# A change to a kernel

A Trainium2 kernel in raw Bass. Each change is traced through the code before it is run; then its result is given, and at the end why.

## The inputs

From the reference program:

~~~python
kernel_name = 'mk_decoder_preln_d4_seqx_r8_30cd80'
~~~

The reference program's inputs, by name, type and shape:

~~~text
x: float32 [8, 128, 256]
ctx_2048: float32 [8, 128, 256]
mask_BxS2_if1: int32 [8, 128]
mask_BxS2_bk0: bool [8, 128]
L0_attn_Wu: float32 [256, 256]
L0_attn_bu: float32 [256]
L0_attn_Wv: float32 [256, 256]
L0_attn_bv: float32 [256]
L0_attn_Wg1: float32 [64, 256]
L0_attn_bg1: float32 [64]
L0_attn_Wg2: float32 [256, 64]
L0_attn_bg2: float32 [256]
L0_attn_conv_w: float32 [256, 1, 3]
L0_attn_conv_b: float32 [256]
L0_xattn_w: float32 [256]
L0_xattn_u: float32 [256]
L0_ffn_router_w: float32 [32, 256]
L0_ffn_gate_w: float32 [32, 96, 256]
L0_ffn_up_w: float32 [32, 96, 256]
L0_ffn_down_w: float32 [32, 256, 96]
L1_attn_Wq: float32 [256, 256]
L1_attn_Wk: float32 [256, 64]
L1_attn_Wv: float32 [256, 64]
L1_attn_Wo: float32 [256, 256]
L1_xattn_wq: float32 [256, 2048]
L1_xattn_wk: float32 [256, 512]
L1_xattn_wv: float32 [256, 512]
L1_xattn_wo: float32 [2048, 256]
L1_xattn_wk_ctx: float32 [256, 512]
L1_xattn_wv_ctx: float32 [256, 512]
L1_xattn_q_norm_w: float32 [128]
L1_xattn_k_norm_w: float32 [128]
L1_ffn_gate_w: float32 [256, 8]
L1_ffn_gate_b: float32 [8]
L1_ffn_expert_w: float32 [8, 256, 256]
L1_ffn_expert_b: float32 [8, 256]
L2_attn_W_in: float32 [256, 1288]
L2_attn_conv_w: float32 [768, 4]
L2_attn_conv_b: float32 [768]
L2_attn_dt_bias: float32 [8]
L2_attn_A_log: float32 [8]
L2_attn_D_param: float32 [8]
L2_attn_norm_w: float32 [512]
L2_attn_W_out: float32 [512, 256]
L2_xattn_w_q: float32 [256, 256]
L2_xattn_w_k: float32 [64, 256]
L2_xattn_w_v: float32 [64, 256]
L2_xattn_w_o: float32 [256, 256]
L2_xattn_b_o: float32 [256]
L2_ffn_w_gate: float32 [1024, 256]
L2_ffn_w_up: float32 [1024, 256]
L2_ffn_w_down: float32 [256, 1024]
L3_attn_in_proj_w: float32 [2112, 256]
L3_attn_conv1d_weight: float32 [1536, 1, 4]
L3_attn_conv1d_bias: float32 [1536]
L3_attn_z_bias: float32 [512]
L3_attn_D: float32 [64]
L3_attn_out_proj_w: float32 [256, 512]
L3_ffn_Wr: float32 [16, 256]
L3_ffn_br: float32 [16]
L3_ffn_W1: float32 [1024, 256]
L3_ffn_W2: float32 [256, 1024]
~~~

## The kernel

This version passes the check below. Parts that the changes do not touch are left out, as marked.

~~~python
from contextlib import ExitStack
import numpy as np
import concourse.bass as bass
from concourse import mybir
P = 128
NB = 8
D = 256
N = NB * P
G = 512
BANKS = 8
NEG = -1e30
LOW, IMM = -3.0e38, -3.3e38
# ... lines 13 to 17 left out
CST = dict(ident=128, tri=128, strict=128, ones=128, causal=128, cos1=128, sin1=128,
# ... lines 19 to 26 left out
W_L1F = dict(gate=16, e=4096)
W_L2A = dict(inp=2 * 1288, out=1024)
W_L2X = dict(q=512, k=512, v=128, o=512)
W_L2F = dict(gate=2048, up=2048, down=2048)
# ... lines 31 to 55 left out
def plans():
# ... lines 57 to 59 left out
    guv = [[(k, rc, g) for g in range(2) for k in ("gate", "u", "v")] for rc in range(2)]
# ... lines 61 to 69 left out
    for m in range(CHUNKS):
        l += [(k, m, g) for g in range(2) for k in ("gate", "up")]
# ... lines 72 to 113 left out
    for what, b in quantised_order():
        if what == "in":
            l += [(k, b, h) for h in range(2) for k in ("gate", "up")]
# ... lines 117 to 207 left out
def build(nc, a, out):
    plan = plans()
    job_of, bank_of, use_of = banks(plan)
    with ExitStack() as ctx:
# ... lines 212 to 217 left out
        cst_t, vec_t = sb("cst", ncst), sb("vec", nvec)
# ... lines 219 to 228 left out
        PS = ctx.enter_context(nc.psum_tensor("PS", [P, BANKS * G], F32))
        def cst(name, p0=0, p1=P):
            return cst_t[p0:p1, slice(*cst_at[name])]
# ... lines 232 to 260 left out
            def next(self):
                self.taken += 1
                return self.taken
        act_to_pe, dve_to_pe = Handoff("act_to_pe"), Handoff("dve_to_pe")
        act_to_dve, dve_to_act = Handoff("act_to_dve"), Handoff("dve_to_act")
# ... lines 266 to 299 left out
        dve_step, dve_last = stepper("dve_own")
        act_step, act_last = stepper("act_own")
        def bank(j, rows=P, cols=G):
            return PS[0:rows, bank_of[j] * G:bank_of[j] * G + cols]
        def full(j):
            return bank_full[bank_of[j]], use_of[j] + 1
# ... lines 306 to 309 left out
        def r3(ap, b):
            return ap.rearrange("p (a b) -> p a b", b=b)
        def xt(c, lo, hi, T=None):
# ... lines 313 to 315 left out
        def W(arena, sizes, name, lo=0, hi=None, p1=P, base=0):
# ... lines 317 to 319 left out
        def wk(lo, n, p0=0, p1=P):
            return work[p0:p1, lo:lo + n]
        def wkb(lo, n, p0=0, p1=P):
# ... lines 323 to 509 left out
        def _(pool):
# ... lines 511 to 528 left out
            for part in range(3):
# ... lines 530 to 532 left out
                nc.gpsimd.tensor_copy(r3(pick[lo:lo + 32, :], 32), cst("ident", lo, lo + 32)[:, lo:lo + 32].unsqueeze(2).to_broadcast([32, 32, 32])).then_inc(pick_ready, 1)
# ... lines 534 to 573 left out
            def turn(q, cos, sin):
                h = lambda ap, lo: ap[lo:lo + 64]
                t = r3(pool_rot, P)
                bc = lambda ap, lo, n: ap[lo:lo + n, :].unsqueeze(1).to_broadcast([n, 4, P])
# ... lines 578 to 616 left out
            nc.gpsimd.tensor_copy(r3(decay_left(0, 8)[0:64, :], 64), cst("ident", 0, 64)[:, 0:64].unsqueeze(1).to_broadcast([64, 16, 64])).then_inc(decay_rows, 1)
            pool.wait_ge(decay_rows, 1)
            nc.gpsimd.tensor_scalar(decay_left(0, 8)[64:96, :].rearrange("p (u f z) -> p u f z", f=2, z=64),
                                    by_half.unsqueeze(1).unsqueeze(3).to_broadcast([32, 8, 2, 64]), -1.0, None, ALU.mult).then_inc(decay_rows, 1)
# ... lines 621 to 630 left out
            for i, n in enumerate(("gate", "up", "down")):
# ... lines 632 to 696 left out
            for slot in (0, 4):
                nc.gpsimd.tensor_copy(decay_right(slot, 4)[64:96, :].rearrange("p (u h z) -> p u h z", h=8, z=64),
                                      by_head.unsqueeze(1).unsqueeze(3).to_broadcast([32, 4, 8, 64])).then_inc(decay_rows, 1)
                pool.wait_ge(decay_rows, 3 + slot // 4)
            nc.gpsimd.tensor_copy(r3(by_channel, 8), identb[0:64, 0:64].unsqueeze(2).to_broadcast([64, 64, 8])).then_inc(by_channel_ready, 1)
            pool.wait_ge(steps_ready, 1)
            for g in range(2):
# ... lines 704 to 707 left out
                nc.gpsimd.tensor_tensor(r3(rx, 64), r3(rx, 64), vec("D3").unsqueeze(1).to_broadcast([P, 4, 64]), ALU.mult).then_inc(skip_rates, 1)
# ... lines 709 to 711 left out
                def scale_x(i):
                    for c in range(4):
                        x8 = l3a_x(i).rearrange("p (a c w) -> p a c w", c=4, w=32)[:, :, c, c * 8:c * 8 + 8]
                        by = lambda per_head: per_head[:, i * 64:(i + 1) * 64].rearrange("p (a c) -> p a c", c=4)[:, :, c].unsqueeze(2)
                        nc.gpsimd.tensor_tensor(l3a_xa(i).rearrange("p (a c w) -> p a c w", c=4, w=8)[:, :, c, :], x8[0:64],
                                                by(to_end).to_broadcast([64, 16, 8]), ALU.mult).then_inc(x_scaled, 1)
                        nc.gpsimd.tensor_tensor(wk(i * G, G).rearrange("p (a c w) -> p a c w", c=4, w=8)[:, :, c, :], x8,
                                                by(rx).to_broadcast([P, 16, 8]), ALU.mult).then_inc(x_scaled, 1)
                for i in range(3):
                    scale_x(i)
                for u in range(0, 32, 2):
# ... lines 723 to 728 left out
                    nc.gpsimd.tensor_tensor(r3(l3a_g(u), 64), r3(l3a_g(u), 64), shared.unsqueeze(1).to_broadcast([P, 8, 64]), ALU.mult).then_inc(even_scores, 1)
# ... lines 730 to 732 left out
        def _(pe):
# ... lines 734 to 787 left out
            def heads(layer, wo, pad):
                kbd = r3(wk(0, 8 * N), N)
                for key in heads_plan(SUMS_AT if layer == "l2x" else None):
# ... lines 791 to 798 left out
                    if key[0] == "s":
# ... lines 800 to 806 left out
                        for u, o in zip(units, os):
# ... lines 808 to 810 left out
                            else:
                                mm(r3(o, P), identb[:, :], pad[:, b * P:(b + 1) * P].unsqueeze(1).to_broadcast([P, 4, P]), True, False)
# ... lines 813 to 865 left out
            for rc in range(2):
# ... lines 867 to 869 left out
                for g in range(2):
                    o = begin("l0a", "gate", rc, g)
# ... lines 872 to 924 left out
            for m in range(CHUNKS + 1):
                if m < CHUNKS:
# ... lines 927 to 929 left out
                    for g in range(2):
                        for i, n in enumerate(("gate", "up")):
# ... lines 932 to 1165 left out
            for what, b in quantised_order():
                if what == "qt":
                    quantised_transposes("l2f", 1)
                if what == "in":
                    g, t = b // 4, b % 4 * P
                    for h in range(2):
                        for i, n in enumerate(("gate", "up")):
# ... lines 1173 to 1204 left out
            def running_sums():
                pe.wait_ge(steps_ready, 1)
                sums = [begin("l3a", "cum", half) for half in range(2)]
                for half, o in enumerate(sums):
                    lo = 64 * half
                    for b in range(NB):
                        ins = nc.tensor.matmul(o[0:64, b * 64:b * 64 + 64], wk(14336 + b * 64, 64, lo, lo + 64), cst("tri", lo, lo + 64)[:, lo:lo + 64],
# ... lines 1212 to 1383 left out
        def _(act):
# ... lines 1385 to 1411 left out
            for rc in range(2):
                if rc == 1:
                    evac("l0a", "ctx", CT, (0, 1))
                for g in range(2):
                    j = J("l0a", "gate", rc, g)
                    act.wait_ge(*full(j))
                    f(wk(1024 + rc * N + g * G, G), bank(j), ACT.Sigmoid, bias=vec("bg2", rc)).then_inc(*act_step(act_to_dve))
# ... lines 1419 to 1423 left out
            f(sm(140, 4), sm(128, 4), ACT.Exp).then_inc(*act_step(act_to_dve))
            for c in range(2):
                kp, ek, _, e = l0x_tiles(c)
                act.wait_ge(dve_to_act.sem, dve_to_act.next())
                f(ek, kp, ACT.Exp).then_inc(*act_step(act_to_dve))
                f(e, kp, ACT.Exp, bias=sm(134 + c, 1)).then_inc(*act_step(act_to_dve))
# ... lines 1430 to 1465 left out
            f(wk(4096, 256), wk(4096, 256), ACT.Exp).then_inc(*act_step(act_to_dve))
            for m in range(CHUNKS):
                for g in range(2):
                    j = J("l0f", "gate", m, g)
# ... lines 1470 to 1510 left out
            def heads(layer):
                for key in heads_plan(SUMS_AT if layer == "l2x" else None):
# ... lines 1513 to 1522 left out
                    if layer == "l2x" and key[0] == "s" and key[1] in (3, 9, 15):
# ... lines 1524 to 1527 left out
                        f(WB[:, 9216:9216 + 2048], W(WB, W_L2F, ("gate", "up", "down")[i]), ACT.Abs, accum_out=sm(128 + i, 1)).then_inc(weight_sums, 1)
# ... lines 1529 to 1565 left out
            for t in range(-4, 34):
                w, r = t // 4 + 1, t % 4
                if 0 <= t < 32:
                    for s_ in range(2):
# ... lines 1570 to 1573 left out
                        for i in range(2):
                            q = 2 * s_ + i
                            f(l1x_p(t)[:, q * D:(q + 1) * D], bank(j)[:, i * D:(i + 1) * D], ACT.Exp,
                              bias=sm(704 + (t % 4) * 16 + 4 + q, 1), scale=sm(640 + (t // 4 % 4) * 16 + r * 4 + q, 1),
                              accum_out=sm(704 + (t % 4) * 16 + 8 + q, 1)).then_inc(*act_step(*([act_to_dve] if i == 1 else [])))
                        act.wait_ge(*act_last())
                        act.sem_inc(bank_free[bank_of[j]], 1)
                if w < 8:
                    if r == 0:
# ... lines 1583 to 1589 left out
                        f(l1x_sq(0), bank(j), ACT.Square).then_inc(*act_step(act_to_dve if turned_by_dve(w, "k") else to_turn))
# ... lines 1591 to 1598 left out
                    for hh in queries_at(w, r):
# ... lines 1600 to 1604 left out
                        f(l1x_sq(1 + hh), bank(j), ACT.Square).then_inc(*act_step(act_to_dve if turned_by_dve(w, hh) else to_turn))
# ... lines 1606 to 1635 left out
            for n in range(32):
# ... lines 1637 to 1639 left out
                for i in range(2):
                    f(t[:, i * D:(i + 1) * D], t[:, i * D:(i + 1) * D], ACT.Relu,
                      scale=wk(5376, 64)[:, (2 * bp + i) * 8 + e:(2 * bp + i) * 8 + e + 1]).then_inc(*act_step(*([act_to_dve] if i else [])))
# ... lines 1643 to 1646 left out
            def own_tap(j, dst, tap, bias):
                act.wait_ge(*full(j))
                f(dst, bank(j), ACT.Identity, scale=tap, bias=bias).then_inc(*act_step(act_to_dve))
            def softplus(lo, n, rates=None):
# ... lines 1651 to 1655 left out
                if rates is not None:
                    f(sm(128, 8), rates, ACT.Exp).then_inc(*act_step(act_to_dve))
                f(wk(lo + n, n), wk(lo + n, n), ACT.Ln, bias=vec("one")).then_inc(*act_step(act_to_dve))
# ... lines 1659 to 1710 left out
            def gates(b):
                for h in range(2):
                    j = J("l2f", "gate", b, h)
# ... lines 1714 to 1718 left out
                    f(l2f_gate(b)[:, h * G:(h + 1) * G], bank(j), ACT.Silu, scale=sm(184 + b, 1)).then_inc(*act_step(act_to_dve))
# ... lines 1720 to 1758 left out
            act.wait_ge(hidden_scales.sem, 2)
            f(h4, h4, ACT.Identity, scale=sm(168 + 4, 1), bias=plus_magic).then_inc(*act_step())
            act.wait_ge(*act_last())
            f(wkb(14336, 8192)[:, 4 * 1024:5 * 1024], h4, ACT.Identity, bias=less_magic).then_inc(*act_step(whole_by_act))
            whole(5)
            hidden_evac(4)
            whole(6)
            whole(7)
            hidden_evac(6)
            def split_sums(part):
                for half in range(2):
                    j = J("l3a", "cum", half)
                    if part < 2:
                        act.wait_ge(cum_sums, 2 * part + half + 1)
                    else:
                        act.wait_ge(*full(j))
                    f(cum_part(part)[:, :, half, :], r3(bank(j, 64), 64), ACT.Copy, scale=-1.0).then_inc(cum_parts, 1)
                    if part == 2:
                        act.wait_ge(cum_parts, 5 + half)
                        act.sem_inc(bank_free[bank_of[j]], 1)
            def own(cc, g):
                own_tap(J("l3a", "c", cc, g), wk(cc * G, G), vec("cw3", cc * 4 + 3), vec("cb3", cc))
            def silu(cc):
                act.wait_ge(dve_to_act.sem, dve_to_act.next())
                t = wk(cc * G, G)
                f(t, t, ACT.Silu).then_inc(*act_step(*([act_to_pe] if cc in (3, 11) else [])))
            def gate(cc, g):
                j = J("l3a", "z", 4 * g + cc)
                act.wait_ge(*full(j))
                f(wk(8192 + cc * G, G), bank(j), ACT.Silu, bias=vec("z_bias", cc)).then_inc(*act_step(j))
            ln("l3a")
            softplus_in, softplus_out = wk(13312, 512), wk(13824, 512)
            act.wait_ge(dve_to_act.sem, dve_to_act.next())
            f(softplus_out, softplus_in, ACT.Abs).then_inc(*act_step())
            act.wait_ge(*act_last())
            f(softplus_out, softplus_out, ACT.Exp, scale=-1.0).then_inc(*act_step())
            act.wait_ge(*act_last())
            own(0, 0)
            f(softplus_out, softplus_out, ACT.Ln, bias=vec("one")).then_inc(*act_step(act_to_dve))
            for g in range(2):
                for cc in range(1 if g == 0 else 0, 5):
                    own(cc, g)
                if g == 0:
                    split_sums(0)
                own(5, g)
                if g == 0:
                    split_sums(1)
                own(6, g)
                if g == 0:
                    split_sums(2)
                own(7, g)
                if g:
                    act.wait_ge(*freed(J("l3a", "ya", 0, 7)))
                j = J("l3a", "ea", g)
                act.wait_ge(*full(j))
                f(to_end, bank(j, 64, 256), ACT.Exp).then_inc(*act_step(j))
                for half in range(2):
                    j = J("l3a", "eb", g, half)
                    act.wait_ge(*full(j))
                    f(from_half.rearrange("p (i c w) -> p c i w", i=4, c=4)[:, 2 * half:2 * half + 2], bank(j).rearrange("p (c i w) -> p c i w", c=2, i=4),
                      ACT.Exp, scale=-1.0).then_inc(*act_step(j))
                for cc in range(4):
                    silu(cc)
                own(8, g)
                silu(4)
                own(9, g)
                if g == 0:
                    act.wait_ge(windows_zero, 6)
                for i in range(4):
                    j = J("l3a", "x", 4 * g + i)
                    act.wait_ge(*full(j))
                    for c in range(4):
                        f(l3a_x(i).rearrange("p (a c w) -> p a c w", c=4, w=32)[:, :, c, c * 8:c * 8 + 8],
                          bank(j).rearrange("p (a c w) -> p a c w", c=4, w=8)[:, :, c, :], ACT.Copy).then_inc(*act_step(*([j] if c == 3 else [])))
                    act.wait_ge(*act_last())
                    act.sem_inc(windows_filled, 1)
                    if i % 2:
                        silu(5 + i // 2)
                        if i == 1:
                            own(10, g)
# ... lines 1839 to 1850 stand in the diff
                            act.wait_ge(*full(j))
                            if i >= 2:
                                act.wait_ge(*full(J("l3a", "ya", g, 2 * i - 3)))
                            f(r3(l3a_cbo(i, par), 64), r3(bank(j, 64), P)[:, :, 64:P], ACT.Copy).then_inc(*act_step(act_to_dve))
                    j = J("l3a", "seg", g, u)
                    act.wait_ge(*full(j))
                    if u % 2:
                        f(bank(j), bank(j), ACT.Exp).then_inc(*act_step(act_to_dve))
                        continue
                    if u >= 8:
                        act.wait_ge(*full(J("l3a", "ya", g, (u - 8) // 4)))
                        act.wait_ge(*full(J("l3a", "yb", g, (u - 8) // 4)))
                    elif g == 0 and u == 4:
                        for i in range(2):
                            act.wait_ge(cum_parked[i], 48)
                        act.wait_ge(late_parts, 48)
                    f(l3a_g(u), bank(j), ACT.Exp).then_inc(*act_step(j))
            ln("l3x")
            for g in range(2):
                act.wait_ge(dve_to_act.sem, dve_to_act.next())
                f(wk(g * G, G), wk(g * G, G), ACT.Exp, scale=1.0 / 16).then_inc(*act_step(act_to_dve))
                act.wait_ge(*act_last())
                act.sem_inc(act_to_pe.sem, act_to_pe.give())
            for g in range(2):
                j = J("l3x", "t", g)
                act.wait_ge(*full(j))
                f(wk(1024 + g * G, G), bank(j), ACT.Copy).then_inc(*act_step(j))
            for g in range(2):
                normalise(g)
                evac("l3f", "ln", XT, (0,), (g,))
            evac_logits("l3f", "r")
            act.wait_ge(dve_to_act.sem, dve_to_act.next())
            f(wk(4096, 128), wk(4096, 128), ACT.Exp).then_inc(*act_step(act_to_dve))
            for k, (m, g) in enumerate(hidden_order()):
                j = J("l3f", "h", m, g)
                act.wait_ge(*full(j))
                f(wk(m * N + g * G, G), bank(j), ACT.Gelu).then_inc(*act_step(act_to_dve))
                act.wait_ge(*act_last())
                act.sem_inc(bank_free[bank_of[j]], 1)
                if k == 5:
                    j = J("l3f", "mt")
                    act.wait_ge(*full(j))
                    f(wkb(8256, 1024, 0, 16), bank(j, 16).bitcast(BF16), ACT.Copy).then_inc(*act_step(j))
        @block.vector
        def _(dve):
            v = nc.vector
            J = lambda *k: job_of[k]
            def stats(*blocks):
                dve.wait_ge(*dve_last())
                for b in blocks:
                    v.bn_stats(sm(b * 6, 6), X[:, b * D:(b + 1) * D]).then_inc(*dve_step())
                dve.wait_ge(*dve_last())
                for b in blocks:
                    v.bn_aggr(sm(64 + b * 2, 2), sm(b * 6, 6)).then_inc(*dve_step(*([dve_to_pool] if b % 4 == 3 else [])))
            def roots(g, *to):
                mean = r3(sm(64 + 8 * g, 8), 2)[:, :, 0]
                dve.wait_ge(pool_to_dve.sem, pool_to_dve.next())
                v.scalar_tensor_tensor(sm(80 + 4 * g, 4), mean, -1.0, sm(88 + 4 * g, 4), ALU.mult, ALU.mult).then_inc(*dve_step(*to))
            def normalise(b, *to):
                v.tensor_scalar(XN[:, b * D:(b + 1) * D], X[:, b * D:(b + 1) * D],
                                sm(64 + 2 * b, 1), sm(88 + b, 1), ALU.subtract, ALU.mult).then_inc(*dve_step(*to))
            def normalise_half(g):
                roots(g, dve_to_act)
                normalise(4 * g, dve_to_pe)
                normalise(4 * g + 2, dve_to_pe)
            def evac_half(layer, g):
                j = J(layer, "ln", g, 1)
                dve.wait_ge(*full(j))
                v.tensor_copy(xt(1, g * G, (g + 1) * G), bank(j)).then_inc(*dve_step(j))
            def ln(layer):
                for g in range(2):
                    normalise_half(g)
                for g in range(2):
                    evac_half(layer, g)
                dve.wait_ge(*dve_last())
            def residual(layer):
                for bp in range(4):
                    j = J(layer, "o", bp)
                    dve.wait_ge(*full(j))
                    x2 = X[:, bp * G:(bp + 1) * G]
# ... lines 1931 to 1972 left out
            for rc in range(2):
                for g in range(2):
                    gt = wk(1024 + rc * N + g * G, G)
                    ug, vg, cs = wk(3072, G), wk(3584, G), wk(4096, G)
                    dve.wait_ge(act_to_dve.sem, act_to_dve.next())
# ... lines 1978 to 2002 left out
            for c in range(2):
                kp, _, _, _ = l0x_tiles(c)
                v.scalar_tensor_tensor(b3(kp), sm(160, P).unsqueeze(1).to_broadcast([P, NB, P]), sm(132 + c, 1),
                                       b3(xt(c, 0, N)), ALU.mult, ALU.add).then_inc(*dve_step(dve_to_act))
            dve.wait_ge(act_to_dve.sem, act_to_dve.next())
# ... lines 2008 to 2010 left out
            for c in range(2):
# ... lines 2012 to 2015 left out
                dve.wait_ge(act_to_dve.sem, act_to_dve.next())
# ... lines 2017 to 2023 left out
                dve.wait_ge(act_to_dve.sem, act_to_dve.next())
# ... lines 2025 to 2048 left out
            def softmax_top(j, n, k, wt, bias=None):
# ... lines 2050 to 2053 left out
                v.tensor_tensor(r3(lg, n), r3(bank(j, P, NB * n), n),
                                sm(96, NB).unsqueeze(2).to_broadcast([P, NB, n]), ALU.subtract).then_inc(*dve_step(dve_to_act))
# ... lines 2056 to 2058 left out
                dve.wait_ge(act_to_dve.sem, act_to_dve.next())
# ... lines 2060 to 2078 left out
            v.tensor_tensor(r3(wt, NE), r3(wt, NE), sm(104, NB).unsqueeze(2).to_broadcast([P, NB, NE]), ALU.mult).then_inc(*dve_step())
# ... lines 2080 to 2088 left out
            for m in range(CHUNKS):
# ... lines 2090 to 2092 left out
                for g in range(2):
                    lo = g * G
                    dve.wait_ge(*freed(J("l0f", "gate", m, g)))
# ... lines 2096 to 2152 left out
            def products(b):
                for h in range(2):
                    dve.wait_ge(act_to_dve.sem, act_to_dve.next())
                    dve.sem_inc(bank_free[bank_of[J("l2f", "gate", b, h)]], 1)
# ... lines 2157 to 2176 left out
            def inverse_of(x):
# ... lines 2178 to 2185 left out
                v.tensor_copy(r3(inverse_spread(x), 8), inverse.unsqueeze(2).to_broadcast([P, 16, 8])).then_inc(inverse_sums, 1)
# ... lines 2187 to 2255 left out
            tb = lambda ap: ap.unsqueeze(1).to_broadcast([P, 4, P])
            for g in range(2):
# ... lines 2258 to 2260 left out
                v.tensor_tensor(r3(l1a_k(g), P), r3(bank(j, 64), P), cst("cos1", 0, 64).unsqueeze(1).to_broadcast([64, 4, P]), ALU.mult).then_inc(*dve_step())
                v.tensor_tensor(r3(t[0:64, :], P), r3(bank(j)[64:128, :], P), cst("sin1", 64, 128).unsqueeze(1).to_broadcast([64, 4, P]), ALU.mult).then_inc(*dve_step(j))
# ... lines 2263 to 2286 left out
            def rotate(q, cos, sin):
                h = lambda ap, lo: ap[lo:lo + 64]
                t = r3(rot, P)
                bc = lambda ap, lo: ap[lo:lo + 64, :].unsqueeze(1).to_broadcast([64, 4, P])
# ... lines 2291 to 2297 left out
            def first_turn(r):
                kk = l1x_k(0, 1)
                if r == 0:
                    dve.wait_ge(act_to_dve.sem, act_to_dve.next())
                    rotate(kk, kcos, ksin)
                    for hh in range(2):
                        dve.wait_ge(act_to_dve.sem, act_to_dve.next())
# ... lines 2305 to 2312 left out
            for t in range(-3, 36):
# ... lines 2314 to 2336 left out
                if 0 <= t < 32:
                    dve.wait_ge(act_to_dve.sem, act_to_dve.next())
                    dve.wait_ge(act_to_dve.sem, act_to_dve.next())
# ... lines 2340 to 2358 left out
            v.tensor_tensor(r3(vals, width)[:, :, 0:8], r3(bank(j, P, 256), 32)[:, :, 0:8],
                            vec("gate_b").unsqueeze(1).to_broadcast([P, NB, 8]), ALU.add).then_inc(*dve_step(j))
# ... lines 2361 to 2365 left out
            for n in range(32 + 2):
                if n < 32:
# ... lines 2368 to 2370 left out
                    v.tensor_tensor(r3(wk((n % 4) * G, G), D), r3(bank(j), D),
                                    expert_b[:, e * D:(e + 1) * D].unsqueeze(1).to_broadcast([P, 2, D]), ALU.add).then_inc(*dve_step(dve_to_act))
# ... lines 2373 to 2376 left out
                if n >= 2:
                    m = n - 2
                    bp = m // 16 * 2 + m % 2
                    dve.wait_ge(act_to_dve.sem, act_to_dve.next())
# ... lines 2381 to 2393 left out
            def conv(j, dst, taps):
                dve.wait_ge(*full(j))
                dve.wait_ge(act_to_dve.sem, act_to_dve.next())
# ... lines 2397 to 2402 left out
            b8 = lambda ap, m: ap.unsqueeze(2).to_broadcast([P, ap.shape[1], m])
# ... lines 2404 to 2406 left out
            for g in range(2):
                for cc in range(6):
                    if (g, cc) == (1, 2):
                        j = J("l2a", "rt")
                        dve.wait_ge(*full(j))
                        v.tensor_tensor(r3(raw, 8), r3(bank(j, P, 256), 32)[:, :, 24:32], vec("dt_bias").unsqueeze(1).to_broadcast([P, NB, 8]), ALU.add).then_inc(*dve_step(j))
# ... lines 2413 to 2420 left out
            for what in ("rates", "logarithm"):
                dve.wait_ge(act_to_dve.sem, act_to_dve.next())
            v.scalar_tensor_tensor(dt, raw, 0.0, wk(14400, 64), ALU.max, ALU.add).then_inc(*dve_step())
            dve.wait_ge(*dve_last())
            v.scalar_tensor_tensor(r3(am, 8), r3(dt, 8), -1.0, sm(128, 8).unsqueeze(1).to_broadcast([P, NB, 8]), ALU.mult, ALU.mult).then_inc(*dve_step())
            dve.wait_ge(*dve_last())
            for b in range(NB + 5):
                if b < NB:
                    if b >= 2:
                        dve.wait_ge(*full(J("l2a", "seg", b - 2, 1)))
                    v.tensor_tensor(r3(XN[:, (b % 2) * 1024:(b % 2 + 1) * 1024], P), b8(am[:, b * 8:(b + 1) * 8], P),
                                    cst("tri").unsqueeze(1).to_broadcast([P, 8, P]), ALU.mult).then_inc(*dve_step(decay_steps))
                if 1 <= b <= NB:
# ... lines 2434 to 2440 left out
                    v.tensor_tensor(cbm, bank(j, P, P), cst("tri"), ALU.mult).then_inc(*dve_step(j))
# ... lines 2442 to 2447 left out
                    v.tensor_tensor(r3(e_, P), r3(e_, P), cbm.unsqueeze(1).to_broadcast([P, 8, P]), ALU.mult).then_inc(*dve_step(decayed_scores))
# ... lines 2449 to 2466 left out
            v.tensor_tensor(r3(X[:, :], D), r3(X[:, :], D), vec("b_o").unsqueeze(1).to_broadcast([P, NB, D]), ALU.add).then_inc(*dve_step())
            dve.wait_ge(*dve_last())
            for g in range(2):
                j = J("l2x", "mask", g)
                dve.wait_ge(*full(j))
                v.tensor_tensor(r3(masks[:, g * G:(g + 1) * G], P), r3(bank(j), P), cst("causal").unsqueeze(1).to_broadcast([P, 4, P]),
# ... lines 2473 to 2481 left out
                maxima(b)
            products(4)
            hidden_factors(0)
            products(5)
            maxima(4)
            products(6)
            maxima(5)
            products(7)
            maxima(6)
            maxima(7)
            hidden_evac(1)
            scaled_residual("l2f", 0, 200)
            hidden_factors(1)
            hidden_evac(3)
            scaled_residual("l2f", 1, 200)
            scaled_residual("l2f", 2, 200)
            scaled_residual("l2f", 3, 200)
            hidden_evac(5)
            scaled_residual("l2f", 4, 200)
            hidden_evac(7)
            for b in range(5, NB):
                scaled_residual("l2f", b, 200)
            dve.wait_ge(*dve_last())
            ln("l3a")
            raw, dt, rx = wk(13312, 512), wk(14336, 512), wk(14848, 512)
            def later_tokens(slot):
                v.tensor_scalar(r3(decay_right(slot, 4)[0:64, :], 64), cst("strict", 0, 64)[:, 0:64].unsqueeze(1).to_broadcast([64, 32, 64]),
                                NEG, None, ALU.mult).then_inc(masked_rows, 1)
            later_tokens(0)
            j = J("l3a", "dt")
            dve.wait_ge(*full(j))
            v.tensor_copy(raw, bank(j)).then_inc(*dve_step(dve_to_act))
            dve.wait_ge(*dve_last())
            dve.sem_inc(bank_free[bank_of[j]], 1)
            dve.wait_ge(*dve_last())
            later_tokens(4)
            conv(J("l3a", "c", 0, 0), wk(0, G), ("cw3", 0))
            dve.wait_ge(act_to_dve.sem, act_to_dve.next())
            v.scalar_tensor_tensor(rx, raw, 0.0, wk(13824, 512), ALU.max, ALU.add).then_inc(*dve_step())
            dve.wait_ge(*dve_last())
            v.tensor_scalar(dt, rx, -1.0, None, ALU.mult).then_inc(*dve_step())
            dve.wait_ge(*dve_last())
            dve.sem_inc(steps_ready, 1)
            for g in range(2):
                def inverse_steps(half):
                    lo = 256 * half
                    v.reciprocal(rx[:, lo:lo + 256], rx[:, lo:lo + 256]).then_inc(steps_inverse, 1)
                for cc in range(1 if g == 0 else 2, 12):
                    conv(J("l3a", "c", cc, g), wk(cc * G, G), ("cw3", cc * 4))
                    if (g, cc) == (0, 6):
                        inverse_steps(0)
                def scores(u):
                    j = J("l3a", "seg", g, u)
                    dve.wait_ge(act_to_dve.sem, act_to_dve.next())
                    if u >= 8:
                        dve.wait_ge(*full(J("l3a", "ya", g, (u - 8) // 4)))
                        dve.wait_ge(*full(J("l3a", "yb", g, (u - 8) // 4)))
                    if (g, u) == (0, 5):
                        for i in range(2):
                            dve.wait_ge(cum_parked[i], 48)
                        dve.wait_ge(late_parts, 48)
                    cbm = l3a_cbm(u // 8, u % 2)[:, (u % 8 // 2) * 64:(u % 8 // 2 + 1) * 64]
                    v.tensor_tensor(r3(l3a_g(u), 64), r3(bank(j), 64), cbm.unsqueeze(1).to_broadcast([P, 8, 64]), ALU.mult).then_inc(*dve_step(j))
                def outp(b):
                    j = J("l3a", "o", b)
                    dve.wait_ge(*full(j))
                    x1 = X[:, b * D:(b + 1) * D]
                    v.tensor_tensor(x1, bank(j, P, D), x1, ALU.add).then_inc(*dve_step(j))
                    stats(b)
                def gated(t):
                    q = t // 2 - 2
                    i, c2 = q // 2, 2 * (q % 2)
                    yz = r3(wk(17408 + (i % 2) * G + c2 * P, 2 * P), P)
                    z = wk(8192 + c2 * G, 2 * G).rearrange("p (c t) -> p c t", c=2)[:, :, i * P:(i + 1) * P]
                    far = wk(16896 + (q % 2) * P, P)
                    j, j2 = J("l3a", "ya", g, q), J("l3a", "yb", g, q)
                    dve.wait_ge(*full(j))
                    dve.wait_ge(*full(j2))
                    if q == 0:
                        dve.wait_ge(*freed(J("l3a", "z", 4 * g + 3)))
# ... lines 2562 to 2570 stand in the diff
                        gated(t)
                    if t >= 8 and t % 4 == 0:
                        outp(4 * g + t // 4 - 2)
                    if t < 16:
                        i = (t + 1) // 4
# ... lines 2576 to 2586 stand in the diff
                                dve.wait_ge(*dve_last())
                                dve.sem_inc(even_masks, 1)
                        if masked:
                            dve.wait_ge(*dve_last())
                    if t % 4 == 2 and 4 <= t < 20:
                        gated(t)
                    if t < 16:
                        scores(2 * t + 1)
                    if (g, t) == (0, 17):
                        inverse_steps(1)
                    if g == 0 and t in (16, 17):
                        conv(J("l3a", "c", t - 16, 1), wk((t - 16) * G, G), ("cw3", (t - 16) * 4))
                outp(4 * g + 3)
                dve.wait_ge(*dve_last())
            ln("l3x")
            for g in range(2):
                j = J("l3x", "s", g)
                dve.wait_ge(*full(j))
                v.tensor_reduce(sm(128 + 4 * g, 4), r3(bank(j), P), AX.X, ALU.max).then_inc(*dve_step())
                dve.wait_ge(*dve_last())
                v.tensor_tensor(r3(wk(g * G, G), P), r3(bank(j), P), b8(sm(128 + 4 * g, 4), P), ALU.subtract).then_inc(*dve_step(dve_to_act))
                dve.wait_ge(*dve_last())
                dve.sem_inc(bank_free[bank_of[j]], 1)
            j = J("l3x", "val")
            dve.wait_ge(*full(j))
            v.tensor_copy(sm(136, 8), bank(j, P, 8)).then_inc(*dve_step(j))
            for g in range(2):
                dve.wait_ge(act_to_dve.sem, act_to_dve.next())
                v.tensor_reduce(sm(144 + 4 * g, 4), r3(wk(g * G, G), P), AX.X, ALU.add).then_inc(*dve_step())
                dve.wait_ge(*dve_last())
            v.reciprocal(sm(144, 8), sm(144, 8)).then_inc(*dve_step())
            dve.wait_ge(*dve_last())
            v.tensor_tensor(sm(144, 8), sm(144, 8), sm(136, 8), ALU.mult).then_inc(*dve_step())
            dve.wait_ge(*dve_last())
            for bp in range(4):
                j = J("l3x", "o", bp)
                dve.wait_ge(*full(j))
                for i in range(2):
                    b = 2 * bp + i
                    x1 = X[:, b * D:(b + 1) * D]
                    v.scalar_tensor_tensor(x1, bank(j)[:, i * D:(i + 1) * D], sm(144 + b, 1), x1, ALU.mult, ALU.add).then_inc(*dve_step(*([j] if i else [])))
                stats(2 * bp, 2 * bp + 1)
                if bp == 2:
                    normalise_half(0)
            evac_half("l3f", 0)
            normalise_half(1)
            evac_half("l3f", 1)
            j = J("l3f", "rt")
            dve.wait_ge(*full(j))
            lg = wk(4096, 128)
            v.tensor_tensor(r3(lg, 16), r3(bank(j, P, 256), 32)[:, :, 0:16], vec("br").unsqueeze(1).to_broadcast([P, NB, 16]), ALU.add).then_inc(*dve_step(j))
            dve.wait_ge(*dve_last())
            v.tensor_reduce(sm(128, 8), r3(lg, 16), AX.X, ALU.max).then_inc(*dve_step())
            dve.wait_ge(*dve_last())
            v.tensor_tensor(r3(lg, 16), r3(lg, 16), b8(sm(128, 8), 16), ALU.subtract).then_inc(*dve_step(dve_to_act))
            dve.wait_ge(*dve_last())
            dve.wait_ge(act_to_dve.sem, act_to_dve.next())
            width = 16 + 4
            vals = wk(4608, NB * width)
            v.memset(vals, LOW).then_inc(*dve_step())
            dve.wait_ge(*dve_last())
            v.tensor_copy(r3(vals, width)[:, :, 0:16], r3(lg, 16)).then_inc(*dve_step())
            dve.wait_ge(*dve_last())
            topk(vals, 16, 4, width, wk(5120, 64), wk(5184, 64))
            v.tensor_copy(r3(wkb(8768, 1024, 0, 16), 64), cst("ident", 0, 16)[:, 0:16].unsqueeze(2).to_broadcast([16, 16, 64])).then_inc(*dve_step())
            v.tensor_scalar(r3(wkb(8192, 128), 16), r3(vals, width)[:, :, 0:16], IMM, None, ALU.is_equal).then_inc(*dve_step(dve_to_pe))
            dve.wait_ge(*dve_last())
            for m, g in hidden_order():
                dve.wait_ge(act_to_dve.sem, act_to_dve.next())
                j = J("l3f", "m", m, g)
                dve.wait_ge(*full(j))
                t = wk(m * N + g * G, G)
                v.tensor_tensor(t, bank(j), t, ALU.mult).then_inc(*dve_step(j))
            for bp in range(4):
                j = J("l3f", "o", bp)
                dve.wait_ge(*full(j))
                x2 = X[:, bp * G:(bp + 1) * G]
                v.tensor_tensor(x2, bank(j), x2, ALU.add).then_inc(x_final, 1)
def _cols(w):
    w = np.asarray(w)
    if w.shape[0] < P:
        w = np.concatenate([w, np.zeros((P - w.shape[0], w.shape[1]), w.dtype)])
# ... lines 2669 to 2674 left out
def _constants():
# ... lines 2676 to 2678 left out
    c["tri"] = (i[:, None] <= i[None, :]) * 1.0
# ... lines 2680 to 2746 left out
~~~

## The check

Each version is built for the chip and then run in the instruction-level simulator with its race detector on. The run must end, and the outputs must be finite and agree with the reference within bounds. A version can fail by a data race, a semaphore race, a deadlock, NaN or inf, wrong values, a read of memory that it has not written, or a refusal by the build. The simulator fills memory that was never written with NaN and refuses most reads of bytes that still belong to an earlier tile.

## Change 1, to the kernel above

~~~diff
--- before.py
+++ after.py
@@ -1839,12 +1839,13 @@
                 silu(7)
                 gate(0, g)
                 own(11, g)
-                for cc in range(8, 11):
+                for cc in range(8, 12):
                     silu(cc)
-                    gate(cc - 7, g)
-                silu(11)
+                    if cc < 10:
+                        gate(cc - 7, g)
+                gate(3, g)
                 for u in range(32):
-                    if u == 1 or u % 8 == 6 and u < 30:
+                    if u == 0 or u % 8 == 6 and u < 30:
                         i = (u + 2) // 8
                         for par in range(2):
                             j = J("l3a", "cb", g, i, par)
@@ -2562,9 +2563,10 @@
                         dve.wait_ge(*freed(J("l3a", "eb", g, 1)))
                     v.tensor_tensor(far, bank(j)[:, P:2 * P], from_half[:, i * 256 + c2 * 64:i * 256 + c2 * 64 + P], ALU.mult).then_inc(*dve_step())
                     dve.wait_ge(*dve_last())
-                    v.tensor_tensor(r3(far, 64), r3(bank(j2, P, P), 64), r3(far, 64), ALU.add).then_inc(*dve_step(j2))
+                    late = bank(j2, P, P)
+                    v.tensor_tensor(r3(late, 64), r3(late, 64), r3(far, 64), ALU.add).then_inc(*dve_step())
                     dve.wait_ge(*dve_last())
-                    v.tensor_tensor(yz[:, :, 64:P], r3(far, 64), z[:, :, 64:P], ALU.mult).then_inc(*dve_step())
+                    v.tensor_tensor(yz[:, :, 64:P], r3(late, 64), z[:, :, 64:P], ALU.mult).then_inc(*dve_step(j2))
                     v.tensor_tensor(yz[:, :, 0:64], r3(bank(j, P, P), 64), z[:, :, 0:64], ALU.mult).then_inc(*dve_step(j))
                 for t in range(20):
                     if t % 4 == 0 and 4 <= t < 20:
@@ -2576,11 +2578,13 @@
                         masked = t == 0 or t % 4 == 3 and t < 15
                         for par in range(2 if masked else 0):
                             j = J("l3a", "cb", g, i, par)
-                            dve.wait_ge(act_to_dve.sem, act_to_dve.next())
+                            dve.wait_ge(*full(j))
                             if par == 0 and i > 1:
                                 dve.wait_ge(even_scores, 16 * g + 4 * i - 4)
                             dve.wait_ge(*dve_last())
                             for lo in (0, 64):
+                                if lo:
+                                    dve.wait_ge(act_to_dve.sem, act_to_dve.next())
                                 v.tensor_tensor(r3(l3a_cbm(i, par)[lo:lo + 64, :], 64), r3(bank(j)[lo:lo + 64, :], P)[:, :, lo:lo + 64],
                                                 cst("tri", lo, lo + 64)[:, lo:lo + 64].unsqueeze(1).to_broadcast([64, 4, 64]), ALU.mult).then_inc(*dve_step(*([j] if lo else [])))
                             if par == 0:
~~~

### Trace

1. Hunks in order.
- ACT, end of the silu/gate block: the order silu8, gate1, silu9, gate2, silu10, gate3, silu11 becomes silu8, gate1, silu9, gate2, silu10, silu11, gate3. It touches `wk(cc * G, G)`, the `z` banks, `dve_to_act` and `act_to_pe`.
- ACT, `cb` evacuation: the first pair moves from `u == 1` to `u == 0`. It touches the `cb` banks for i=0, `l3a_cbo` and `act_to_dve`.
- DVE `gated`: the sum goes to `late`, which is `bank(j2, P, P)` in PSUM, instead of `far`. The release of j2 moves one instruction later.
- DVE masks: the wait before `lo = 0` becomes `full(j)`, and the `act_to_dve` wait moves before `lo = 64`.

2. Silu and gate order. Is a handoff miscounted? For cc=8..11 the calls are silu8, gate1, silu9, gate2, silu10, silu11; the `if cc < 10` guard stops the gates at 2, and `gate(3, g)` follows. Gates 1, 2 and 3 each still occur once. Each silu takes one `dve_to_act.next()`, and the silus stay in order 8, 9, 10, 11. Gates take no such count.
`silu(11)` needs conv(11) on DVE, which needs `own(11, g)`, issued before the loop. Nothing in that chain needs gate(3). `act_to_pe` is given at cc 3 and 11 only, so its order stands. The DVE reader of gate 3 waits on `freed(J("l3a", "z", 4 * g + 3))` at q == 0, and ACT executes in FIFO order, so gates 1 and 2 lie before it. This part holds.

3. `cb` moved to u=0. The index is i=(0+2)//8=0, the same as (1+2)//8=0. Later trips are u=6, 14, 22 giving i=1, 2, 3, unchanged. What is the order of `act_to_dve` increments? Before: seg0 (no DVE signal), cb par 0, cb par 1, seg1, seg3, seg5, cb i=1 twice, seg7. After: cb par 0, cb par 1, seg0, seg1, and the rest alike. DVE takes at t=0 two for cb and then one in `scores(1)`; t=1 takes one (u=3); t=2 takes one (u=5); t=3 takes two for i=1 and then one for u=7. The two sequences agree. The last masked trip, t=11, has i=3 and takes two before `scores(23)`; ACT issues that pair at u=22, before seg 23. This also agrees.

4. Can u=0 deadlock? ACT now waits for `full(cb, g, 0, 0)` and `full(cb, g, 0, 1)` before it frees the seg 0 bank. A hang would need PE to require the seg 0 bank, or something ACT does after it, before writing these cb jobs. PE's issue order and the bank plan are left out. The printed lines show no such cycle.

5. `gated` operands. `v.tensor_tensor(r3(late, 64), r3(late, 64), r3(far, 64), ALU.add)` has one PSUM input (`late`) and one SBUF input (`far`). The PSUM rule allows one PSUM tensor input. The dtype of PS is F32, so the write is 4 bytes wide. In and out have identical patterns. The next instruction reads `late` from PSUM and `z` from `wk` in SBUF, which is again one PSUM input. The offset P*4 bytes is aligned.

6. `gated` ordering. `dve.wait_ge(*full(j2))` precedes the add, and the bank is not released until the yz multiply, whose `dve_step(j2)` now carries the release. `dve.wait_ge(*dve_last())` stands between the in-place write and its read. ACT only waits on `full(J("l3a", "yb", ...))` and does not read that bank in the printed lines. `far` is written by the multiply, waited on, and read once by the add. Its next writer on the same slot is two q later, after further own waits. No fault arises here.

7. The masks at t=0, g=0, par=0. DVE waits `full(cb, 0, 0, 0)` and, since i=0, skips `even_scores`. Then `for lo in (0, 64)` begins with lo=0, where `if lo:` is false, so no `act_to_dve` wait is taken. It reads `bank(j)[0:64, :]` through `[:, :, 0:64]`: partitions 0 to 63 of bank j, columns 0–63 of each 128.
ACT for the same job waits `full(j)` and reads `r3(bank(j, 64), P)[:, :, 64:P]`: partitions 0 to 63 of the same bank, columns 64–127 of each 128. What orders these two reads? Both become eligible on the same `bank_full` value. The removed line, `dve.wait_ge(act_to_dve.sem, act_to_dve.next())` before the loop, made DVE start only after ACT's copy had completed. It now stands before lo=64. That read uses partitions 64 to 127, which ACT's copy never touches, so of DVE's two reads of bank j the wait guards only the one in the quadrants that were already disjoint.

8. Do disjoint columns and two reads make this harmless? The Trainium skill's PSUM page says no: two different engines on one bank and one 32-partition quadrant collide, ScalarE read against VectorE read included, even at disjoint columns, and colliding reads return wrong data. The quadrants 0–31 and 32–63 are shared here. Guarding must go by bank and quadrant.

9. Could another wait close it? `dve.wait_ge(*dve_last())` is DVE's own. `even_scores` comes from the pool engine and applies only for i > 1. At i=2 or 3 it tells of pool progress on earlier even units, not of ACT's copy of this cb job. In ACT's code, i >= 2 waits `full(ya, g, 2i-3)` before copying, which does not order the pair. At i=0 and i=1 nothing intervenes. par 1 repeats the same pattern. The reverse order is not enforced either, since ACT does not wait for DVE's lo=0 step.

10. Write side of the early mask. Does `l3a_cbm(i, par)[0:64]` overwrite a slot still being read? Even units are read by the pool, guarded by `even_scores` for i > 1. Odd units are read by DVE itself, and `dve_last` is waited on. The g=1 start follows `gated` for all of g=0, whose `full(ya, 0, 7)` lies behind the last scores. The release `[j] if lo else []` comes after the `act_to_dve` wait, so PE cannot overwrite bank j under ACT's copy.

11. Weighing. The handoff counts, the gate reorder and the PSUM in-place sum hold on the printed lines. The hang at u=0 stays unsupported. The unordered pair is ACT's `l3a_cbo` copy and DVE's lo=0 mask multiply, both on partitions 0–63 of the cb bank and both released by `full(j)`. It exists for every masked trip and is met first at g=0, t=0. The remaining doubt is whether the detector counts read against read, since the values and byte ranges alone would come out right. The forecast is a PSUM bank conflict reported as a data race.

Verdict before the run: it fails with a data race (chance of passing: 27 in 100).

### Result

The version failed with a data race.

~~~text
PsumBankConflict: PSUM bank conflict (core 0): DVE READ(PS) and the earlier Activation READ(PS) both use PSUM bank 7, partitions 0-31, and nothing orders them: the earlier instruction is Activation instruction #1479 and engine DVE is only synchronized with Activation instructions through #1477.
Prior Instruction I-12078 : ACT Activation wait:S[bank_full7]>=137 out=[dt.float32@WB_set+10272:[[12288, 64], [1, 256]]] in=[dt.float32@PS_set+3648:[[4096, 64], [128, 4], [1, 64]], 0, 1, 0] func=ActivationFunctionType.Copy  update:S[act_to_dve]++1
Current Instruction I-15791 : DVE TensorTensor wait:S[dve_to_act]>=286 out=[dt.float32@work_set+16384:[[18432, 64], [1, 256]]] in=[dt.float32@PS_set+3584:[[4096, 64], [128, 4], [1, 64]], dt.float32@cst_set+128:[[1796, 64], [0, 4], [1, 64]]] op=AluOpType.mult  update:S[dve_own]++1
~~~

## Trying a fix

Step 7 found this fault: Activation #1479, the `l3a_cbo` copy, and DVE I-15791, the `lo = 0` mask, both read bank 7 on partitions 0-31, while DVE is synchronized only through #1477. The repair must put ACT's completion before `lo = 0`; taking `lo = 64` first keeps the early start.

~~~diff
--- before.py
+++ after.py
@@ -2583,9 +2583,9 @@
                                 dve.wait_ge(even_scores, 16 * g + 4 * i - 4)
                             dve.wait_ge(*dve_last())
-                            for lo in (0, 64):
-                                if lo:
+                            for lo in (64, 0):
+                                if lo == 0:
                                     dve.wait_ge(act_to_dve.sem, act_to_dve.next())
                                 v.tensor_tensor(r3(l3a_cbm(i, par)[lo:lo + 64, :], 64), r3(bank(j)[lo:lo + 64, :], P)[:, :, lo:lo + 64],
-                                                cst("tri", lo, lo + 64)[:, lo:lo + 64].unsqueeze(1).to_broadcast([64, 4, 64]), ALU.mult).then_inc(*dve_step(*([j] if lo else [])))
+                                                cst("tri", lo, lo + 64)[:, lo:lo + 64].unsqueeze(1).to_broadcast([64, 4, 64]), ALU.mult).then_inc(*dve_step(*([] if lo else [j])))
                             if par == 0:
                                 dve.wait_ge(*dve_last())
~~~

The early multiply now reads partitions 64-127, which ACT's copy never touches; the one on 0-63 follows the `act_to_dve` wait. Each job still takes one count, and bank j is released by the second multiply, after both readers. The remaining risks are a hidden conflict over the early write to `l3a_cbm`, or a fault in the in-place `late` sum or the move to `u == 0`. None shows in the printed lines, so a pass is likely. Chance of passing: 87 in 100.

The patched version passed the check.

The run confirms that taking `lo = 64` first lets the check pass. The patch cures the fault: the copy and the `lo = 0` multiply are ordered, though no chip ran it. It gives up only the early start of the lower half, since the upper half now starts early instead. "must" in the cause is too strong: ACT waiting for DVE's read would also order the pair. The other hunks passed together and were not tested alone.

## Why change 1 failed

The deciding rule comes from the Trainium skill's PSUM page: two engines may not use one bank in one 32-partition quadrant at once, even for two reads of disjoint columns. Before the change, the `act_to_dve` wait stood ahead of both halves, so ACT's copy had completed before either multiply. A chip would be harmed if the reads overlap in time: the page measured such collisions raising the error and mostly returning wrong data.

The trace in hindsight. The forecast was right. Step 7 decided it by asking what orders the two reads, and step 8 applied the bank and quadrant rule. One side remark is false, in step 5: "The offset P*4 bytes is aligned". `bank(j2, P, P)` starts at `bank_of[j2] * G`, so its offset within the bank is 0; the aligned verdict still stands. The result settles step 11's doubt: the detector does count read against read. Step 11 places the first conflict at g=0, t=0; the message prints no job, so that is only likely. Step 4 could not see PE's order or the bank plan; the patched version passes with `u == 0` kept, so no hang arises there.

To carry over. When a wait moves between the partition halves of a PSUM read, list which 32-partition quadrants the other engine reads or writes in that bank, and check that something still orders its access and the half that shares them, in either direction, even if both only read disjoint columns.
